# A change to a kernel

A Trainium2 kernel in raw Bass. Each change is traced through the code before it is run; then its result is given, and at the end why.

## The inputs

The reference program's inputs, by name, type and shape:

~~~text
L0_attn_x: float32 [4, 512, 256]
L0_attn_w_qa: float32 [256, 192]
L0_attn_q_norm_w: float32 [192]
L0_attn_w_qb: float32 [192, 3072]
L0_attn_w_kva: float32 [256, 128]
L0_attn_kv_norm_w: float32 [64]
L0_attn_w_kvb: float32 [64, 4096]
L0_attn_w_o: float32 [2048, 256]
L0_ffn_gate_w: float32 [64, 256]
L0_ffn_experts_w1: float32 [64, 176, 256]
L0_ffn_experts_w2: float32 [64, 256, 176]
L0_ffn_shared_gate_up: float32 [704, 256]
L0_ffn_shared_down: float32 [256, 352]
L1_attn_in_proj_w: float32 [1160, 256]
L1_attn_conv_w: float32 [512, 1, 4]
L1_attn_conv_b: float32 [512]
L1_attn_out_proj_w: float32 [256, 512]
L1_attn_A_log: float32 [8]
L1_attn_D_skip: float32 [512]
L1_attn_dt_bias: float32 [8]
L1_ffn_gate_w: float32 [704, 256]
L1_ffn_up_w: float32 [704, 256]
L1_ffn_down_w: float32 [256, 704]
L1_ffn_gate_s: float32 [704]
L1_ffn_up_s: float32 [704]
L1_ffn_down_s: float32 [256]
~~~

## The kernel

This version passes the check below. Parts that the changes do not touch are left out, as marked.

~~~python
import math
from contextlib import ExitStack
import numpy as np
import concourse.bass as bass
from concourse import mybir
F32 = mybir.dt.float32
BF16 = mybir.dt.bfloat16
ALU = mybir.AluOpType
ACT = mybir.ActivationFunctionType
AX = mybir.AxisListType
P = 128
BATCH, SEQ, DIM = 4, 512, 256
TOKENS = BATCH * SEQ
TILES = TOKENS // P
TB = SEQ // P
# ... lines 16 to 43 left out
def build(nc, a, out):
    ctx = ExitStack()
    with ctx:
# ... lines 47 to 94 left out
        r2 = sb("r2", [P, 14336])
# ... lines 96 to 106 left out
        def carve(arena, at, shape, parts=P):
# ... lines 108 to 155 left out
        before, e = carve(scratch, e, (TB + 1, EXPERTS))
# ... lines 157 to 222 left out
        def issue_loads(sp):
# ... lines 224 to 236 left out
            for c, (lo, n) in enumerate(SH_CHUNKS):
# ... lines 238 to 320 left out
        def norm_tensor(pe, N, b, of, k, at=None):
# ... lines 322 to 326 left out
        def norm_evacuate(eng, copy, N, b, k, at=None):
# ... lines 328 to 360 left out
        A = {k: sem(f"a_{k}") for k in
             ("pad", "proj", "sq", "ms", "root", "inv", "cq", "kr", "rope_a", "kv", "vt", "v",
              "q", "qs", "rope_p", "rope_pa", "rope_v", "rope_va", "qt", "qte",
              "s", "max", "exp", "rr", "norm", "pt", "pte", "pv", "ote", "y", "res")}
        NU = HG * TB
# ... lines 366 to 383 left out
        def att_tensor(pe):
            def project(b):
                need(pe, A["exp"], NU * GROUPS * b)
# ... lines 387 to 440 left out
            def scores(g, u):
                i, h = u // HG, u % HG
                n = (i + 1) * P
                need(pe, A["exp"], NU * g + u - 3)
# ... lines 445 to 558 left out
        def att_scalar(act):
# ... lines 560 to 585 left out
            def exps(g, u):
# ... lines 587 to 589 left out
                nc.scalar.activation(prob[:, u % 4, 0:(i + 1) * P], bank[SCORE[u % 4]][:, 0:(i + 1) * P], ACT.Exp,
                                     bias=negmax[:, u:u + 1], scale=1.0,
                                     accum_out=rowsum[:, u:u + 1]).then_inc(A["exp"], 1)
# ... lines 593 to 641 left out
        def att_vector(dve, route):
# ... lines 643 to 670 left out
            def first_ropes(b):
                for n, i in enumerate((1, 3)):
# ... lines 673 to 718 left out
            def inverse_sum(g, u):
                dve.wait_ge(A["exp"], NU * g + u + 1)
# ... lines 721 to 748 left out
                elif u < 0 and not first:
                    evacuate(g - 1, u + NU)
                if 1 <= at <= NU:
                    normalize(g, at - 1)
                elif at == 0 and not first:
                    normalize(g - 1, NU - 1)
            def row(b):
                for hg in range(GROUPS):
                    g = b * GROUPS + hg
                    for at in range(NU):
                        if at == 0 and hg:
                            inverse_sum(g - 1, NU - 1)
                        slot(g, at)
                        if b:
                            route_slot(b - 1, hg, at)
                for at in range(NU, NU + LAG):
                    slot(b * GROUPS + GROUPS - 1, at)
            rope_keys(0)
            inverse(0, 0)
            latents(0, 0)
            inverse(0, 1)
            latents(0, 1)
            first_ropes(0)
            for b in range(BATCH):
                more = b + 1 < BATCH
                row(b)
                if more:
                    rope_keys(b + 1)
                    inverse(b + 1, 0)
                residual(b, 0)
                if more:
                    inverse(b + 1, 1)
                    latents(b + 1, 0)
                stats_of(b, 0)
                residual(b, 1)
                if more:
                    latents(b + 1, 1)
                stats_of(b, 1)
                residual(b, 2)
                stats_of(b, 2)
                residual(b, 3)
                stats_of(b, 3)
                norm_variance(dve, N1, b)
                need(dve, M["sent"], 16 * TB * TOPK * b)
                norm_apply(dve, N1, b, xn1)
                if more:
                    first_ropes(b + 1)
        def rope(api, eng, i, parts_done, n_parts, done, tmp):
            q = qs[:, i, :].rearrange("p (h c) -> p h c", h=HG)
            ta = tmp[:, 0, :].rearrange("p (h c) -> p h c", h=HG)
            tb = tmp[:, 1, :].rearrange("p (h c) -> p h c", h=HG)
            half = DR // 2
            c = cosq[:, i, :].unsqueeze(1).to_broadcast([P, HG, DR])
            s1 = sinq[:, i, 0:half].unsqueeze(1).to_broadcast([P, HG, half])
            s2 = sinq[:, i, half:DR].unsqueeze(1).to_broadcast([P, HG, half])
            api.tensor_tensor(ta, q[:, :, KVL:QE], c, ALU.mult).then_inc(parts_done, 1)
            api.tensor_tensor(tb[:, :, 0:half], q[:, :, KVL + half:QE], s1, ALU.mult).then_inc(parts_done, 1)
            api.tensor_tensor(tb[:, :, half:DR], q[:, :, KVL:KVL + half], s2, ALU.mult).then_inc(parts_done, 1)
            eng.wait_ge(parts_done, n_parts)
            api.tensor_tensor(q[:, :, KVL:QE], ta, tb, ALU.add).then_inc(done, 1)
        def att_pool(pool):
            nc.gpsimd.memset(wqe2[QL2:P], 0.0).then_inc(A["pad"], 1)
            nc.gpsimd.memset(cq2[QL2:P], 0.0).then_inc(A["pad"], 1)
            n = 0
            def turn(g, i):
                nonlocal n
                pool.wait_ge(A["qs"], TB * g + i + 1)
                need(pool, A["rope_p"], n)
                rope(nc.gpsimd, pool, i, A["rope_pa"], 3 * n + 3, A["rope_p"], qtmp)
                n += 1
            for b in range(BATCH):
                for i in (0, 2):
                    turn(GROUPS * b, i)
                for hg in range(1, GROUPS):
                    for i in range(TB):
                        turn(GROUPS * b + hg, i)
                        if b and hg == GROUPS - 1:
                            if i == 0:
                                send_ready(pool, b - 1)
                            send(b - 1, 2 * i)
# ... lines 829 to 837 stand in the diff
             ("sent", "tr", "trc", "up", "hid", "down", "ey", "out", "used",
              "sgate", "sup", "ssil", "shid", "sdown", "sacc")}
        ZERO_PARTS = 4
        zeroed = [sem(f"m_zeroed{h}") for h in range(2)]
        MCREDIT = ("tr", "trc", "up", "hid", "down", "ey")
        loaded_rows = [sem(f"m_rows{j}") for j in range(LOOP_TILES)]
        loaded_tile = [sem(f"m_tile{j}") for j in range(LOOP_TILES)]
        gathered = [sem(f"m_gath{j}") for j in range(2)]
        def route_logits(pe, c, at):
            pe.wait_ge(N1.done["row"], KC * (c + 1))
            for i in range(TB):
                t = TB * c + i
                for k in range(KC):
                    last = nc.tensor.matmul(bank[at][:, i * EXPERTS:(i + 1) * EXPERTS], xnT[:, k, t * P:(t + 1) * P],
                                            gateT[:, k, :], start=(k == 0), stop=(k == KC - 1))
            last.then_inc(R["lg"], 1)
        def route_counts(pe, c, at):
            pe.wait_ge(R["mask"], c + 1)
            chosen = mask.rearrange("p t e -> p (t e)")
            nc.tensor.matmul(bank[at][:, 0:TB * EXPERTS], le, chosen, start=True, stop=True)
            nc.tensor.matmul(bank[at][:, TB * EXPERTS:], ones[:], chosen, start=True, stop=True)\
                .then_inc(R["count"], 1)
        def route_exp(act, c):
            act.wait_ge(R["sub"], c + 1)
            nc.scalar.activation(comb, comb, ACT.Exp).then_inc(R["exp"], 1)
        class Route:
            def __init__(self, dve):
                self.dve = dve
                self.steps = 0
            def step(self, ins):
                self.steps += 1
                ins.then_inc(R["step"], 1)
                self.dve.wait_ge(R["step"], self.steps)
            def begin(self):
                self.step(nc.vector.memset(before[:, 0, :], 0.0))
            def top(self, c, at):
                self.step(nc.vector.memset(lgs[:, :, EXPERTS:EXPERTS + 2], -LOW))
                self.dve.wait_ge(R["lg"], c + 1)
                nc.vector.tensor_copy(lgs[:, :, 0:EXPERTS], bank[at][:, 0:TB * EXPERTS]
                                      .rearrange("p (t e) -> p t e", t=TB)).then_inc(R["lgs"], 1)
                self.dve.wait_ge(R["lgs"], c + 1)
                for i in range(TB):
                    last = nc.vector.max(top8[:, i, :], lgs[:, i, 0:EXPERTS])
                self.step(last)
            def relative(self, c):
                nc.vector.tensor_tensor(comb, lgs[:, :, 0:EXPERTS], top8[:, :, 0:1].to_broadcast([P, TB, EXPERTS]),
                                        ALU.subtract).then_inc(R["sub"], 1)
                self.dve.wait_ge(R["sub"], c + 1)
                self.step(nc.vector.memset(top8[:, :, TOPK:8], -LOW))
            def select(self, c, tiles):
                for i in tiles:
                    last = nc.vector.match_replace(taken_pad[:, i, :], top8[:, i, :], lgs[:, i, :], LOW)
                self.step(last)
            def chosen(self, c):
                nc.vector.tensor_scalar(mask, taken_pad[:, :, 0:EXPERTS], 0.9 * LOW, None, ALU.is_lt)\
                    .then_inc(R["mask"], 1)
                self.dve.wait_ge(R["mask"], c + 1)
            def running(self, c, at, tiles):
                if tiles[0] == 0:
                    self.dve.wait_ge(R["count"], c + 1)
                    if c:
                        self.step(nc.vector.tensor_copy(before[:, 0, :], before[:, TB, :]))
                for i in tiles:
                    n = (TB + i) * EXPERTS
                    self.step(nc.vector.tensor_tensor(before[:, i + 1, :], before[:, i, :], bank[at][:, n:n + EXPERTS],
                                                      ALU.add))
            def ranks(self, c, at):
                nc.vector.tensor_tensor(key, before[:, 0:TB, :], bank[at][:, 0:TB * EXPERTS]
                                        .rearrange("p (t e) -> p t e", t=TB), ALU.add).then_inc(R["ranked"], 1)
                self.dve.wait_ge(R["ranked"], c + 1)
            def upper(self, c):
                self.step(nc.vector.tensor_scalar(taken, key, 1.0 * SPAN, 1.0 * UPPER, ALU.is_gt, ALU.mult))
                self.step(nc.vector.tensor_tensor(key, key, taken, ALU.add))
            def downward(self, c):
                self.step(nc.vector.tensor_tensor(key, above.unsqueeze(1).to_broadcast([P, TB, EXPERTS]), key,
                                                  ALU.subtract))
                self.step(nc.vector.tensor_tensor(key, key, mask, ALU.mult))
            def nearest(self, c):
                for i in range(TB):
                    last = nc.vector.max(near8[:, i, :], key[:, i, :])
# ... lines 918 to 921 left out
            def shares(self, c):
                self.dve.wait_ge(R["exp"], c + 1)
# ... lines 924 to 976 left out
        def send(c, n):
            t, k = TB * c + n // TOPK, n % TOPK
            nc.gpsimd.indirect_dma_start(
                sent[:, :], bass.IndirectOffsetOnAxis(ap=slots[:, t, k:k + 1], axis=0),
                xn1[:, n // TOPK, :], None).then_inc(M["sent"], 16)
# ... lines 982 to 1125 left out
        def shared_up(pe, b, chunks):
            if b == 0 and chunks[0] == 0:
                pe.wait_ge(A["exp"], NU * GROUPS * BATCH)
# ... lines 1129 to 1141 left out
        def shared_down(pe, b):
# ... lines 1143 to 1145 left out
            for i in range(TB):
# ... lines 1147 to 1150 left out
                for c, (lo, w) in enumerate(SH_CHUNKS):
# ... lines 1152 to 1176 left out
        S = {k: sem(f"s_{k}") for k in
             ("aneg", "pad", "br", "brc", "tap", "conv", "act", "z", "zs", "bcd", "bcde", "dt", "dexp", "dln", "adt",
              "xt", "bct", "bcte", "cum", "es", "au", "seg", "lt", "g", "gm", "mt", "xd1", "xd", "skip",
              "st0", "decay", "st", "yo", "yb", "y1", "ysum", "y4", "out", "res")}
# ... lines 1181 to 1191 left out
        def scale_down(pool):
            for c, (lo, w) in enumerate(FF_CHUNKS):
# ... lines 1194 to 1248 left out
        def ff_down(pe, f, i, at, ahead):
# ... lines 1250 to 1253 left out
            for c, (lo, w) in enumerate(FF_CHUNKS):
# ... lines 1255 to 1275 left out
        def ssm_tensor(pe):
# ... lines 1277 to 1320 left out
            def sums(b):
                pe.wait_ge(S["adt"], b + 1)
                pe.wait_ge(S["xd1"], TB * b + 2)
                for m, w in enumerate((le, gt, ones[:])):
# ... lines 1325 to 1727 left out
        def _(sp):
# ... lines 1729 to 1731 left out
            for h, first in enumerate((0, UPPER + SPAN)):
# ... lines 1733 to 1752 left out
        def _(pool):
# ... lines 1754 to 1767 left out
            for n in range(TB * TOPK):
                send(BATCH - 1, n)
# ... lines 1770 to 1983 left out
~~~

## The check

Each version is built for the chip and then run in the instruction-level simulator with its race detector on. The run must end, and the outputs must be finite and agree with the reference within bounds. A version can fail by a data race, a semaphore race, a deadlock, NaN or inf, wrong values, a read of memory that it has not written, or a refusal by the build. The simulator fills memory that was never written with NaN and refuses most reads of bytes that still belong to an earlier tile.

## Change 1, to the kernel above

~~~diff
--- before.py
+++ after.py
@@ -829,9 +829,9 @@
                             send(b - 1, 2 * i + 1)
                 if b:
                     g = GROUPS * b + GROUPS - 1
-                    for u in range(NU):
-                        pool.wait_ge(A["exp"], NU * g + u + 1)
-                        send(b - 1, 2 * TB + u)
+                    for m, at in enumerate([*range(8 - NU, 0), *range(1, NU, 2)]):
+                        pool.wait_ge(A["exp"], NU * g + at + 1)
+                        send(b - 1, 2 * TB + m)
         R = {k: sem(f"r_{k}") for k in
              ("lg", "lgs", "step", "sub", "exp", "mask", "count", "ranked", "slots", "ends", "row", "trips")}
         M = {k: sem(f"m_{k}") for k in
~~~

### Trace

1. The diff has one hunk, in `att_pool`, under `if b:`.
 - Removed: `for u in range(NU)`, waiting `A["exp"]` at `NU * g + u + 1`, then `send(b - 1, 2 * TB + u)`.
 - Added: the list `[*range(8 - NU, 0), *range(1, NU, 2)]`, enumerated as `m, at`, with a wait at `NU * g + at + 1` and `send(b - 1, 2 * TB + m)`.
 - Touched: waits on `A["exp"]`, increments of `M["sent"]`, reads of `slots` and `xn1`, writes of `sent`. No tile, bank or shape changes.

2. Is the number of sends preserved? The removed loop made NU sends. The new list has (NU - 8) + NU/2 entries for even NU of at least 8, which equals NU only for NU = 16. `NU = HG * TB` with TB = 512/128 = 4, so this needs HG = 4. The line defining HG is left out. The passing code gives a constraint: the turn loop sends n = 0..7, the removed loop n = 8..7+NU, and `need(dve, M["sent"], 16 * TB * TOPK * b)` expects 4·TOPK sends per batch. Hence TOPK = 2 + HG. `top8[:, :, TOPK:8]` must be a nonempty slice for its memset, so HG is below 6. HG = 4 gives TOPK = 6. HG = 2 would give TOPK = 4 and only four entries, leaving four sends absent. The printed lines do not fix HG, but 8 - NU is useful as a negative start only when NU exceeds 8, and HG = 4 makes the count exact. This stays a residual risk.

3. Trips with NU = 16:
 - m = 0: at = -8, wait 16g - 7, send n = 8.
 - m = 7: at = -1, wait 16g, send n = 15.
 - m = 8: at = 1, wait 16g + 2, send n = 16.
 - m = 15: at = 15, wait 16g + 16, send n = 23.
 The indices are 8..23, each once. In `send`, n = 23 gives tile 23 // 6 = 3 and k = 5; n = 8 gives tile 1 and k = 2. All are in range. For b = 1 the total is 8 + 16 = 24 DMAs, or 384 on `M["sent"]`, equal to 16·4·6·1.

4. Can a wait be unreachable or cyclic? Every new threshold is at most that of the old loop at the same m: m = 8 had 16g + 9 and now has 16g + 2; m = 15 had 16g + 16 and keeps it. `exps` increments `A["exp"]` once per unit, so 16g + 16 is reached when group g ends. The Pool has already issued all four `turn(g, i)` of that last group, so the ropes needed by its scores do not stand behind these waits. DVE waits for the 24b sends only after `row(b)`. No new cycle closes.

5. Is the threshold a semaphore race? The printed increment of `A["exp"]` sits on the ScalarE activation, whose queue the Trainium skill's PSUM page describes as strict FIFO. The waits are monotone, and no clear is printed. The negative `at` only names units 8..15 of group g - 1; with b at least 1, g is positive and so is the threshold. This closes.

6. Did the removed exp waits order the reads of `slots`? `slots` comes from the routing steps on DVE, while `A["exp"]` is raised by ScalarE. Sends 0..7 already precede this loop, starting after `send_ready(pool, b - 1)` at i = 0. They read tile 0 in full and k = 0, 1 of tile 1. Sends 8..23 read the rest of tile 1 and tiles 2 and 3. If `send_ready` waited for only part of `slots`, the earlier sends could race with later route steps. Its body is left out. Its argument is the batch alone, and the route work it follows (`ranks`, `nearest`) covers all TB tiles. `send(BATCH - 1, n)` at the end also runs without exp waits, though its preceding lines are left out too. No printed line shows a hazard.

7. Is `xn1` overwritten under a send? `norm_apply(dve, N1, b, xn1)` stands behind `need(dve, M["sent"], 16 * TB * TOPK * b)`. The DMA page says intermediate values do not identify completed transfers when several share a semaphore. Here the threshold is the full sum of every issued send, so each has landed. Earlier issue does not weaken it.

8. Does closer spacing of indirect DMAs matter? Up to eight sends may now follow with thresholds already met. The printed tail issues all 24 sends in a plain loop, with no wait between them. The Trainium skill names a ring carveout for Pool descriptors, but neither total descriptors nor send sizes grow here. The sends read `slots` and `xn1`, while `rope` writes `qtmp` and `qs`; the next batch's ropes keep their own waits.

9. Weighing: the largest risks are the unseen HG, which would starve `M["sent"]` if NU were 8, and the unseen body of `send_ready`. The riskiest new access is the earlier read of `slots` for n = 8..15, ordered by `send_ready(pool, b - 1)`; reuse of `xn1` is closed by the full `M["sent"]` count. The exact match at NU = 16 supports a forecast that the version passes with only its send pacing changed.

Verdict before the run: it passes the check (chance of passing: 88 in 100).

### Result

The version passed the check. It also gave the right result on a Trainium2 chip.

## Why change 1 passed

A near version failed with a data race:

~~~text
RaceCondition: Single-core race (core 0)
READ(r2) without proper synchronization with prior op WRITE(r2) which is Pool instruction #148, but this READ is only synchronized with Pool instructions through #129.
Prior Instruction I-771 :  PL TensorTensor wait:S[a_rope_p]>=15 out=[dt.float32@r2_set+13568:[[14336, 128], [1, 256]]] in=[dt.float32@r2_set+11584:[[14336, 128], [128, 4], [1, 64]], dt.float32@tables_set+512:[[2148, 128], [0, 4], [1, 64]]] op=AluOpType.mult  update:S[a_rope_pa]++1
[cut]
~~~

From that version to this one:

~~~diff
--- before.py
+++ after.py
@@ -830,7 +830,7 @@
                 if b:
                     g = GROUPS * b + GROUPS - 1
-                    for n, at in enumerate([*range(8 - NU, 0), *range(1, NU, 2)]):
+                    for m, at in enumerate([*range(8 - NU, 0), *range(1, NU, 2)]):
                         pool.wait_ge(A["exp"], NU * g + at + 1)
-                        send(b - 1, 2 * TB + n)
+                        send(b - 1, 2 * TB + m)
         R = {k: sem(f"r_{k}") for k in
              ("lg", "lgs", "step", "sub", "exp", "mask", "count", "ranked", "slots", "ends", "row", "trips")}
~~~

The new loop sits inside `att_pool`, where `n = 0` is the running count of Pool ropes. `turn` takes it by `nonlocal n` and builds `need(pool, A["rope_p"], n)` and the last wait of `rope`, `3 * n + 3`, from it. The easiest break is the loop's own variable. The version that passes calls it `m`, so `enumerate` leaves the count alone.

The near version writes `for n, at in enumerate(...)`. With sixteen entries it leaves `n` at 15. The next batch's first `turn` then waits for `A["rope_p"]` 15, which is the message's `wait:S[a_rope_p]>=15`, and its final add waits for `A["rope_pa"]` 3 * 15 + 3 = 48. The message prints no count, but the real one must be higher: the read is synchronized only through Pool #129, while #148 wrote `r2`. #148 is the mult into `ta`. The add `ta, tb` is likely the read; the message does not print it. The rule that a read needs proper synchronization with the prior write comes from the message, and the Python scope comes from the code.

The rest holds by count. The message's `[128, 4]` shape gives HG = 4, so NU = 16 and the sends are 8 to 23, once each; `need(dve, M["sent"], 16 * TB * TOPK * b)` still matches. The near version on the chip: not run.

The trace in hindsight. The outcome was right, but the deciding danger was never examined: step 1 lists the new loop without checking whether its names meet the `nonlocal n` of `turn`, and step 9 names reads of `slots` as riskiest. Steps 2 and 3 carried the forecast; their sums hold. Step 8 is false in "Up to eight sends may now follow with thresholds already met": no printed line holds the `A["exp"]` count back until Pool reaches this loop, so more of the sixteen can be met. Steps 2 and 6 rested on left-out lines. The HG doubt is settled by the message's four heads; the `send_ready` doubt only by a clean race check, its body still unprinted.

To carry over. When a loop is rewritten inside a function whose nested helper uses a `nonlocal` counter for semaphore thresholds, check that no new loop variable takes the counter's name, then recompute the first threshold after the loop.
